# A change to a kernel

A Trainium2 kernel in raw Bass. Each change is traced through the code before it is run; then its result is given, and at the end why.

## The inputs

From the reference program:

~~~python
kernel_name = 'mk_conv_attn_hybrid_d2_conv_nchw128_r2_8d187c'
~~~

The reference program's inputs, by name, type and shape:

~~~text
x: float32 [4, 64, 32, 32]
L0_conv_gamma: float32 [64]
L0_conv_beta: float32 [64]
L0_conv_W_in: float32 [256, 64]
L0_conv_conv_w: float32 [128, 1, 4]
L0_conv_conv_b: float32 [128]
L0_conv_W_x: float32 [36, 128]
L0_conv_W_dt: float32 [128, 4]
L0_conv_b_dt: float32 [128]
L0_conv_A_log: float32 [128, 16]
L0_conv_D_skip: float32 [128]
L0_conv_W_out: float32 [64, 128]
L0_conv_W_p: float32 [64, 64]
L0_conv_b_p: float32 [64]
L0_conv_s1: float32 [1]
L0_conv_s2: float32 [1]
L1_attn_Wq: float32 [64, 64]
L1_attn_Wk: float32 [64, 64]
L1_attn_Wv: float32 [64, 64]
L1_ffn_ffn_w1: float32 [33, 19, 64, 256]
L1_ffn_ffn_b1: float32 [33, 19, 256]
L1_ffn_ffn_w2: float32 [33, 19, 256, 64]
L1_ffn_ffn_b2: float32 [33, 19, 64]
L1_ffn_wq: float32 [33, 19, 64, 64]
L1_ffn_wk: float32 [33, 19, 64, 64]
L1_ffn_wv: float32 [33, 19, 64, 64]
L1_ffn_wo: float32 [33, 19, 64, 64]
L1_ffn_attn_mask: bool [33, 19]
L1_ffn_ffn_mask: bool [33, 19]
~~~

## The kernel

This version passes the check below. Parts that the changes do not touch are left out, as marked.

~~~python
import concourse.bass as bass
from concourse import mybir
from contextlib import ExitStack
FP32 = mybir.dt.float32
BF16 = mybir.dt.bfloat16
I32 = mybir.dt.int32
U32 = mybir.dt.uint32
U8 = mybir.dt.uint8
ALU = mybir.AluOpType
ACT = mybir.ActivationFunctionType
AX = mybir.AxisListType
B, C, L = 4, 64, 1024
DI, NS, DR = 128, 16, 4
NSEQ = 2 * B
NSTEP, NOPS, HID = 33, 19, 256
XW = L + 4
HALF = 512
# ... lines 18 to 20 left out
SCALE = float(C) ** -0.5
IDN, PAIR, CEN, MEAN, CAUS, SELV, IOTA, PERM = 0, 128, 256, 384, 512, 640, 672, 744
CONSTW = PERM + C
MASKW = -(-NSTEP * NOPS // 4)
def atleast(eng, sem, value):
    if not isinstance(value, int) or value > 0:
        eng.wait_ge(sem, value)
# ... lines 28 to 30 left out
class Attention:
    GRP = T2C // 128
    def __init__(self, nc, ctx, w, causal, bufs=None):
        tag = "l1_" if causal else "ex_"
        def sb(name, shape):
            return ctx.enter_context(nc.sbuf_tensor(tag + name, shape, FP32))
        def ps(name, shape):
            return ctx.enter_context(nc.psum_tensor(tag + name, shape, FP32))
        def sem(name):
            return ctx.enter_context(nc.semaphore(tag + name))
# ... lines 41 to 54 left out
        self.turned, self.pts_dve, self.pts_act = sem("turned"), sem("pts_dve"), sem("pts_act")
# ... lines 56 to 58 left out
        for sem, count in counts:
            eng.sem_inc(sem, count)
    def prime_pe(self, pe):
        for sem, count in ((self.q_full, 4), (self.k_full, 4), (self.v_full, 4), (self.s_full, 2 * self.GRP),
                           (self.turned, 4 * self.GRP), (self.o_full, self.GRP)):
            pe.sem_inc(sem, count)
    def prime_act(self, act):
        for sem, count in ((self.q_out, 4), (self.v_act, 2), (self.p_done, 2 * self.GRP), (self.pts_act, 2 * self.GRP), (self.rb_out, self.GRP)):
            act.sem_inc(sem, count)
    def prime_dve(self, dve):
        for sem, count in ((self.k_out, 4), (self.v_dve, 2), (self.nm_done, 2 * self.GRP), (self.pts_dve, 2 * self.GRP),
                           (self.rc_done, self.GRP), (self.o_out, self.GRP)):
# ... lines 71 to 88 left out
        return sum(len(self.halves(v)) for v in range(g)) if self.causal else 2 * g
# ... lines 90 to 103 left out
    def pe_project_v(self, pe, k, src, wv, quads):
        nc = self.nc
        for m in quads:
            atleast(pe, (self.v_dve, self.v_act)[m % 2], 2 * k + m // 2)
            for j in range(4):
                g = 4 * m + j
                last = nc.tensor.matmul((self.ob, self.rb)[m % 2][:, j * 128:(j + 1) * 128],
                                        src[:, g * 128:(g + 1) * 128], wv[:, :], start=True, stop=True)
            last.then_inc(self.v_full, 1)
    def act_project(self, act, k, chunks):
        for c in chunks:
            act.wait_ge(self.q_full, 4 * k + c + 1)
            self.nc.scalar.activation(self.qt[:, c * HALF:(c + 1) * HALF], self.pt[:, 0:HALF], ACT.Copy,
                                      scale=SCALE).then_inc(self.q_out, 1)
# ... lines 118 to 132 left out
    def pe_scores(self, pe, k, g):
# ... lines 134 to 138 left out
        for a in range(0, plain, HALF):
            m = min(HALF, plain - a)
            for r in range(2):
                rows = slice(C * r, C * r + C)
                last = nc.tensor.matmul(self.s[r][:, o + a:o + a + m], self.qt[rows, g * 128:(g + 1) * 128],
# ... lines 144 to 146 left out
        if self.causal:
            for r in range(2):
                rows = slice(C * r, C * r + C)
# ... lines 150 to 154 left out
    def pe_turn(self, pe, k, g, r):
        nc = self.nc
        pe.wait_ge(self.p_done, 2 * (self.GRP * k + g) + r + 1)
        if g == 0 and r == 0 and not self.causal:
            pe.wait_ge(self.q_out, 4 * k + 4)
            pe.wait_ge(self.k_out, 4 * k + 4)
        for h, (a, m) in enumerate(self.halves(g)):
            if r == 0 and not (self.small(g) and self.small(g - 1)):
                atleast(pe, self.pts_act, self.evacs_done(k, g))
            if r == 0 and self.small(g - 1):
                atleast(pe, self.pts_dve, self.evacs_done(k, g))
            if r == 1 and self.small(g):
                atleast(pe, self.pts_act, self.evacs_done(k, g))
            if r == 1 and not self.small(g):
                pe.wait_ge(self.pts_dve, self.evacs_done(k, g) + len(self.halves(g)))
            o = self.turn_start(g, r)
            for j in range(a, a + m, 128):
                last = nc.tensor.transpose(self.pt[:, o + j:o + j + 128], self.p[g % 2][r][:, j:j + 128],
                                           self.w["cst"][:, IDN:IDN + 128])
            last.then_inc(self.turned, 1)
    def pe_values(self, pe, k, g, early=None):
        nc, p, bank = self.nc, g // 8, (self.ob, self.rb)[g % 2]
# ... lines 177 to 191 left out
        for j in range(n):
            for r in range(2):
                last = nc.tensor.matmul(bank[C * r:C * r + C, 0:128], self.vv[:, p * 8 + j, r, :],
# ... lines 195 to 225 left out
    def dve_turned(self, dve, k, g):
        for h, (a, m) in enumerate(self.halves(g)):
            dve.wait_ge(self.turned, self.turns_done(k, g, 0) + h + 1)
            atleast(dve, self.o_full, self.GRP * k + g - 1)
            self.nc.vector.tensor_copy(self.pts[g % 2][0][:, a:a + m], self.pt[:, a:a + m]).then_inc(self.pts_dve, 1)
# ... lines 231 to 270 left out
        bank = (self.ob, self.rb)[g % 2]
# ... lines 272 to 297 left out
def build_all(nc, w, inp, scr, out):
    ctx = ExitStack()
    with ctx:
        def sb(name, shape, dt=FP32):
            return ctx.enter_context(nc.sbuf_tensor(name, shape, dt))
        def ps(name, shape):
# ... lines 304 to 313 stand in the diff
        gate = [gate_all[:, i * L:(i + 1) * L] for i in range(2)]
        dt_all = sb("dt_all", [DI, 2 * L])
        dt = [dt_all[:, i * L:(i + 1) * L] for i in range(2)]
        dtu_all = sb("dtu_all", [DI, 2 * L])
        dtu = [dtu_all[:, i * L:(i + 1) * L] for i in range(2)]
        yg = [sb(f"yg_{i}", [DI, L]) for i in range(2)]
        bcs = [sb(f"bcs_{i}", [128, HALF]) for i in range(2)]
        da = [sb(f"da_{i}", [DI, L]) for i in range(NDA)]
        hh_all = sb("hh_all", [DI, NHH * L])
        hh = [hh_all[:, i * L:(i + 1) * L] for i in range(NHH)]
        hc = [sb(f"hc_{i}", [DI, L]) for i in range(NHC)]
        cc = [sb(f"cc_{i}", [DI, L]) for i in range(NCC)]
# ... lines 326 to 331 stand in the diff
        b_full, dbu_done, da_done, scan_done = sem("b_full"), sem("dbu_done"), sem("da_done"), sem("scan_done")
        pooled_done, hc_done, hc_used = sem("pooled_done"), sem("hc_done"), sem("hc_used")
        y_free, xm_done = sem("y_free"), sem("xm_done")
        px_full = [sem(f"px_full{h}") for h in range(2)]
        px_free = [sem(f"px_free{h}") for h in range(2)]
        u_done, bc_done = sem("u_done"), sem("bc_done")
# ... lines 338 to 343 stand in the diff
        ident, xs = w["cst"][:, IDN:IDN + 128], w["xs"]
        def half(h):
# ... lines 346 to 357 stand in the diff
        def full(s, piece):
            if s == 0:
                return {X: 1, DT: 2, ADD: 3}[piece]
            return 3 + 5 * (s - 1) + outs_before(s - 1) + piece
        def bc_at(s, h):
            return px[h][:, :] if s else pb[1][:, h * HALF:(h + 1) * HALF]
        def full_gate(q):
            return full(q + 1, GATE if q < LAST else X)
        def full_out(b):
            return full(2 * b + 3, ADD) + 1 if b < B - 1 else full_gate(LAST) + 1
        def freed(s):
            return 1 + 2 * (s - 1) + outs_before(s - 1) if s else 0
        def freed_out(b):
            return freed(2 * b + 3) + 2 if b < B - 1 else freed(NSEQ)
        cst = w["cst"]
        nat = gate[1][:, :].rearrange("p (s c) -> p s c", c=128)
        NCA, NCB, NBC, NO, NP_, NQ, NK, NV = range(8)
# ... lines 375 to 380 left out
        sval = sb("sval", [2, 1])
        mixed_done, wp_out = sem("mixed_done"), sem("wp_out")
        a_in, bc0_full = sem("a_in"), [sem(f"bc0_full{h}") for h in range(2)]
        stats, mv = sb("stats", [128, 2, 2, 6]), sb("mv", [128, 2, 2])
        gm, gdev, grs = sb("gm", [128, 2]), sb("gdev", [128, 2]), sb("grs", [128, 2])
        z0, zn = [dbu[p] for p in range(2)], [hh[p] for p in range(2)]
        sq, sd = [dt[1], u2[1]], [dtu[1], yg[1]]
        aff = [[hc[0], hc[1]], [dt[1], dtu[1]]]
# ... lines 389 to 399 stand in the diff
            sem("gsd_done"), sem("grs_done"), sem("z0_done"), sem("dev_done"), sem("sq_done"), sem("var_done"))
        sd_done, rs_done, zn_done, lo_set, hi_set, aff_done = (
            sem("sd_done"), sem("rs_done"), sem("zn_done"), sem("lo_set"), sem("hi_set"), sem("aff_done"))
        xs_in = [sem(f"xs_in{s}") for s in range(NSEQ)]
        late_turned, late_out, wpg_done, wp_full = sem("late_turned"), sem("late_out"), sem("wpg_done"), sem("wp_full")
        sel_done, small_done, skip_set = sem("sel_done"), sem("small_done"), sem("skip_set")
        def xs_at(s):
            return ((s % 2) * B + s // 2) * XW
        xst, vv_at = w["xst"], (B + 2) * XW
# ... lines 409 to 414 left out
        at = Attention(nc, ctx, w, True, bufs)
# ... lines 416 to 450 left out
        wa = [store[:, 128 * i:128 * i + 128] for i in range(4)]
        w1, w2 = store[:, 512:512 + HID], store[:, 768:896].rearrange("p (m c) -> p m c", m=2)
        b1, b2 = store[:, 896:898], store[:, 898:899]
        row, top, idx = store[0:1, 900:932], store[0:1, 932:940], store[0:1, 940:948].bitcast(U32)
        nxt, nxt_i, word = store[0:1, 948:949], store[0:1, 949:950].bitcast(I32), store[0:1, 952:956].bitcast(I32)
        zh = [[[t[:, m * HALF:(m + 1) * HALF] for m in range(2)] for t in pair] for pair in ((hc[1], hc[2]), (cc[2], cc[3]))]
        token = da[2][:, 0:130]
# ... lines 458 to 461 left out
        zeroed, att_loaded, hid_loaded, ffn_loaded = sem("ex_zeroed"), sem("att_loaded"), sem("hid_loaded"), sem("ffn_loaded")
        row_full, pick, word_done, word_read = sem("row_full"), sem("pick"), sem("word_done"), sem("word_read")
        wo_full, h_att, z1_full, zh_act, zh_dve, z2_full, h_ffn = (
# ... lines 465 to 471 stand in the diff
        def run(eng, attend, feed, select=None):
            word_regs = [eng.alloc_register(f"word{i}") for i in range(4)]
# ... lines 474 to 508 left out
        def pe_x(pe, s, h):
            atleast(pe, px_free[h], freed(s))
            if s == 0:
# ... lines 512 to 519 stand in the diff
        def pe_bc(pe, s, h):
            pe.wait_ge(u_done, 2 * s + h + 1)
            if s:
                pe.wait_ge(g_done, 2 * (s - 1) + h + 1)
            else:
                pe.wait_ge(turn_out, len(turns))
            nc.tensor.matmul(bc_at(s, h), w["wbc"][:, :], u2[s % 2][:, half(h)], start=True, stop=True,
                             skip_group_check=True).then_inc(px_full[h] if s else bc0_full[h], 1)
        def pe_dt(pe, s, h):
# ... lines 529 to 534 stand in the diff
            pe.wait_ge(ln_done, 2 * s + h + 1)
            nc.tensor.matmul(px[h][:, :], ident, ex[:, half(h)], start=False, stop=False, skip_group_check=True)
            nc.tensor.matmul(px[h][:, :], ident, rl[:, half(h)], start=False, stop=True,
                             skip_group_check=True).then_inc(px_full[h], 1)
        def pe_gate(pe, q, h):
            if q < LAST:
# ... lines 541 to 553 stand in the diff
                pe.wait_ge(bc_done, 2 * q + 2)
            atleast(pe, scan_done, u - 1)
            for h in range(2):
                last = nc.tensor.matmul(pb[u % 2][:, half(h)], cst[part(h), SELV + n:SELV + n + 1].broadcast_to((C, 128)),
                                        bcs[q % 2][part(h), :], start=True, stop=True)
            last.then_inc(b_full, 1)
        def pe_sum(pe, u):
# ... lines 561 to 564 left out
            for r in range(2):
                if n == 0:
                    atleast(pe, y_free, 2 * (q - 1) + r + 1)
                for t in range(2):
                    last = nc.tensor.matmul(py[part(t), half(r)], ident[part(r), part(r)], hc[u % NHC][part(r), half(t)],
                                            start=(n == 0), stop=(n == NS - 1), skip_group_check=True)
                last.then_inc(hc_used, 1)
        def pe_skip(pe, q):
            for r in range(2):
                for t in range(2):
                    nc.tensor.matmul(py[part(t), half(r)], w["dskd"][part(r), part(r)], u2[q % 2][part(r), half(t)],
                                     start=False, stop=False, skip_group_check=True)
# ... lines 577 to 582 stand in the diff
                for h in range(2):
                    at, rows = (s * B + b) * XW + 3 + h * HALF + h, slice(C * h, C * h + C)
                    to = part(b % 2)
                    nc.tensor.matmul(px[h][to, :], w["skip"][rows, s, to], xs[rows, at:at + HALF], start=(s == 0), stop=False, skip_group_check=True)
        def pe_out_late(pe, b):
            to = part(b % 2)
            for r in range(2):
                pe.wait_ge(y_free, 2 * (2 * b + 1) + r + 1)
                for s in range(2):
                    for t in range(2):
                        last = nc.tensor.matmul(px[t][to, :], w["wo"][part(t), part(r)], yg[s][part(t), half(r)],
                                                start=False, stop=(r == 1 and s == 1), skip_group_check=True)
                        if r == 1 and s == 1:
                            last.then_inc(px_full[t], 1)
# ... lines 597 to 603 left out
        WDT = len(early)
# ... lines 605 to 609 left out
        def pe_turn(pe, n):
            if n == 0:
                pe.wait_ge(scaled, 4)
            if n == 2:
                pe.wait_ge(vec_in, 16 * 6)
            if n == 3:
                pe.wait_ge(act_w_in, 16 * 8)
            if n == WDT + 1:
                pe.wait_ge(mixed_done, 7)
            atleast(pe, turn_out, n - 1)
            if n == WDT:
                pe.wait_ge(turn_out, 4)
                nc.tensor.matmul(turn_at(n), nat_x, wdtT, start=True, stop=True).then_inc(turned, 1)
                return
            src, rows, to, _ = turns[n]
            if n == len(turns) - 1:
                pe.wait_ge(s_spread, 2)
            nc.tensor.transpose(turn_at(n, to.shape), src, cst[0:rows, IDN:IDN + rows]).then_inc(turned, 1)
# ... lines 628 to 630 left out
        def pe_dev(pe, p, h):
            pe.wait_ge(z0_done, 2 * p + h + 1)
            nc.tensor.matmul(dev_at[p][h], cst[:, CEN:CEN + 128], z0[p][:, half(h)], start=True, stop=True).then_inc(dev_done, 1)
# ... lines 634 to 675 left out
        def pe_v(pe, m):
            pe.wait_ge(zq_done, 2 * (m // 2) + 2)
            for j in range(4):
                g = 4 * m + j
                last = nc.tensor.matmul(v_at[m][:, j * 128:(j + 1) * 128], zq[:, g * 128:(g + 1) * 128], w["wv1"][:, :],
# ... lines 681 to 745 left out
        def pe_hidden(pe, k, ka, c):
            pe.wait_ge(h_ffn, NCH * (k - 1) + NCH)
            pe.wait_ge(h_att, NCH * (ka - 1) + c + 1)
            for m, used in ((0, zh_act), (1, zh_dve)):
                for r in range(2):
                    pe.wait_ge(used, 2 * (NCH * k + c) + r - 1)
                    rows = slice(C * r, C * r + C)
# ... lines 753 to 756 left out
        def pe_feed(pe, k, ka, e, n, b):
            pe.wait_ge(hid_loaded, HID_LOADS * k + HID_LOADS)
            pe_hidden(pe, k, ka, 0)
            for c in range(NCH):
# ... lines 761 to 770 left out
                for m, made in ((0, zh_act), (1, zh_dve)):
                    pe.wait_ge(made, 2 * (NCH * k + c) + 2)
                    for r in range(2):
                        last = nc.tensor.matmul(py[C * r:C * r + C, col(c % 2)], w2[:, m, :], zh[c % 2][r][m],
                                                start=(m == 0), stop=(m == 1), skip_group_check=True)
                last.then_inc(z2_full, 1)
# ... lines 777 to 780 left out
        def _(pe):
            ea.prime_pe(pe)
# ... lines 783 to 795 stand in the diff
                pe_turn(pe, n)
            for h in range(2):
                pe_x(pe, 0, h)
            for n in range(WDT + 5, len(turns)):
                pe_turn(pe, n)
# ... lines 801 to 803 left out
                pe_bc(pe, 0, h)
            pe_late(pe)
# ... lines 806 to 811 stand in the diff
            pe.wait_ge(sd_done, 4)
            pe_b(pe, 0)
            for u in range(UNITS):
# ... lines 815 to 837 stand in the diff
                    pe_first_pair(pe, n)
            pe_qk(pe, 0)
            pe_first_pair(pe, NS)
            pe_sum(pe, UNITS - 3)
            pe_qk(pe, 1)
            pe_sum(pe, UNITS - 2)
            pe_scores(pe, 0)
            pe_sum(pe, UNITS - 1)
# ... lines 846 to 932 left out
        def act_one(act, s, h):
            act.wait_ge(d_read, 2 * s + h + 1)
            nc.scalar.activation(ex[:, half(h)], ex[:, half(h)], ACT.Exp, scale=-1.0).then_inc(e_done, 1)
            act.wait_ge(e_done, 2 * s + h + 1)
            nc.scalar.activation(px[h][:, :], ex[:, half(h)], ACT.Identity, bias=w["mone"][:, :], scale=-1.0).then_inc(one_done, 1)
        def act_ln(act, s, h):
            act.wait_ge(lost_done, 2 * s + h + 1)
            nc.scalar.activation(px[h][:, :], px[h][:, :], ACT.Ln, scale=-1.0).then_inc(ln_done, 1)
        def act_dt_out(act, s, h):
            act.wait_ge(px_full[h], full(s, ADD))
            atleast(act, scan_done, NS * (s - 1))
            if s == 1:
                for v in (4, 6):
                    act.wait_ge(xs_in[v], 32)
            nc.scalar.activation(dt[s % 2][:, half(h)], px[h][:, :], ACT.Copy).then_inc(dt_done, 1)
        def act_gate(act, q, h):
            act.wait_ge(px_full[h], full_gate(q))
            atleast(act, y_free, 2 * (q - 2) + h + 1)
            nc.scalar.activation(gate[q % 2][:, half(h)], px[h][:, :], ACT.Silu).then_inc(g_done, 1)
        def act_exp(act, u):
            if u >= UNITS:
                return
            q, n = divmod(u, NS)
            if n == 0:
                act.wait_ge(dt_done, 2 * q + 2)
            if pooled(u):
                if u == 1:
                    act.wait_ge(bc_done, 2)
# ... lines 961 to 972 stand in the diff
            nc.scalar.activation(w["xm2"][r:r + C, at:at + HALF], px[h][r:r + C, :], ACT.Copy).then_inc(xm_done, 1)
            act.wait_ge(xm_done, 2 * b + h + 1)
            act.sem_inc(px_free[h], 1)
# ... lines 976 to 981 left out
        def act_mid_exp(act, call, c):
            act.wait_ge(ln_sd, nth(call, c) + 1)
            nc.scalar.activation(sd_at(c), sd_at(c), ACT.Exp, scale=-0.5).then_inc(ln_rs, 1)
# ... lines 985 to 989 left out
        def act_q(act, c):
            act.wait_ge(at.q_full, c + 1)
            nc.scalar.activation(at.qt[:, col(c)], qk[c][0], ACT.Copy, scale=SCALE).then_inc(at.q_out, 1)
        def act_v(act, m):
            act.wait_ge(at.v_full, m + 1)
            nc.scalar.activation(at.values(m), v_at[m].rearrange("p (g c) -> p g c", c=C), ACT.Copy).then_inc(at.v_act, 1)
# ... lines 996 to 1056 left out
        def _(act):
# ... lines 1058 to 1078 left out
            def group(p):
# ... lines 1080 to 1082 left out
                nc.scalar.activation(grs[:, p:p + 1], gdev[:, p:p + 1], ACT.Exp, scale=-0.5).then_inc(grs_done, 1)
            def raised(h):
                act.wait_ge(zn_done, h + 1)
                if h == 0:
                    act.wait_ge(turn_out, 3)
                    act.wait_ge(pad_set, 1)
                nc.scalar.activation(xs[C:128, 4 + h * HALF:4 + (h + 1) * HALF], zn[0][0:C, half(h)], ACT.Identity,
                                     bias=w["bet"][0:C, :], scale=w["gam"][0:C, :]).then_inc(hi_set, 1)
# ... lines 1091 to 1106 left out
            for piece in (act_dt, act_one, act_bc, act_ln):
                for h in range(2):
# ... lines 1109 to 1114 stand in the diff
            for h in range(2):
                act_dt_out(act, 0, h)
            act.wait_ge(small_done, 1)
# ... lines 1118 to 1144 stand in the diff
                act_q(act, c)
            for r in range(2):
                at.act_exp(act, 0, 0, r)
            for h in range(2):
                act_out(act, B - 1, h)
# ... lines 1150 to 1206 left out
        def dve_dtu(dve, s, h):
            dve.wait_ge(dt_done, 2 * s + h + 1)
            if s >= 2:
                dve.wait_ge(pooled_done, NP * (s - 1))
            if s == 1:
                for v in (5, 7):
                    dve.wait_ge(xs_in[v], 32)
            nc.vector.tensor_tensor(dtu[s % 2][:, half(h)], px[h][:, :], u2[s % 2][:, half(h)], ALU.mult).then_inc(dtu_done, 1)
            dve.wait_ge(dtu_done, 2 * s + h + 1)
            dve.sem_inc(px_free[h], 1)
        def dve_unit(dve, u):
            q, n = divmod(u, NS)
            if n == 0:
                dve.wait_ge(dtu_done, 2 * q + 2)
            if pooled(u):
# ... lines 1222 to 1232 stand in the diff
                                         ALU.mult, ALU.add).then_inc(scan_done, 1)
        def dve_y(dve, q):
            for h in range(2):
                dve.wait_ge(hc_used, 2 * NS * (q + 1) - 1 + h)
# ... lines 1237 to 1239 left out
                nc.vector.tensor_tensor(yg[q % 2][:, half(h)], py[:, half(h)], gate[q % 2][:, half(h)], ALU.mult).then_inc(y_free, 1)
        def dve_turned(dve, n):
            to, by = (w["wdt"][:, :], 1.0) if n == WDT else turns[n][2:]
            dve.wait_ge(turned, n + 1)
            nc.vector.tensor_scalar(to, turn_at(n, to.shape), by, None, ALU.mult).then_inc(turn_out, 1)
        def dve_stats(dve, p):
            dve.wait_ge(x_in[p], 16)
            for h in range(2):
                nc.vector.bn_stats(stats[:, p, h, :], w["xst"][:, p * L + h * HALF:p * L + (h + 1) * HALF]).then_inc(stats_done, 1)
            dve.wait_ge(stats_done, 2 * p + 2)
            nc.vector.bn_aggr(mv[:, p, :], stats[:, p, :, :].rearrange("p h s -> p (h s)")).then_inc(aggr_done, 1)
        def dve_group(dve, p):
            here = slice(p, p + 1)
            dve.wait_ge(pair_done, p + 1)
            nc.vector.tensor_tensor(gdev[:, here], mv[:, p, 0:1], pg[p][:, 0:1], ALU.subtract).then_inc(gn_chain, 1)
            nc.vector.tensor_copy(gm[:, here], pg[p][:, 0:1]).then_inc(gn_chain, 1)
            dve.wait_ge(gn_chain, 3 * p + 1)
            nc.vector.scalar_tensor_tensor(gdev[:, here], gdev[:, here], gdev[:, here], pg[p][:, 1:2], ALU.mult, ALU.add).then_inc(gn_chain, 1)
        def dve_normed(dve, p, h):
            dve.wait_ge(grs_done, p + 1)
            dve.wait_ge(gn_chain, 3 * p + 3)
            at = p * L + h * HALF
            nc.vector.tensor_scalar(z0[p][:, half(h)], w["xst"][:, at:at + HALF], gm[:, p:p + 1], grs[:, p:p + 1],
                                    ALU.subtract, ALU.mult).then_inc(z0_done, 1)
# ... lines 1264 to 1279 left out
        def dve_t1(dve, c):
            dve.wait_ge(ln_rs, nth(IN, c) + 1)
            dve.wait_ge(map_full, c + 1)
            nc.vector.tensor_tensor(mid[c], mid[c], sd_at(c), ALU.mult).then_inc(za_done, 1)
            dve.wait_ge(za_done, c + 1)
            nc.vector.scalar_tensor_tensor(t1[:, col(c)], mid[c], w["bp"][:, :], xst[:, col(c)], ALU.add, ALU.add).then_inc(t1_done, 1)
        def dve_zq(dve, c):
# ... lines 1287 to 1289 left out
            nc.vector.tensor_tensor(zq[:, col(c)], mid[c], sd_at(c), ALU.mult).then_inc(zq_done, 1)
# ... lines 1291 to 1302 left out
        def finish(dve, g):
            here, temp = slice(g * 128, g * 128 + 128), o[:, (g % 8) * 128:(g % 8) * 128 + 128]
# ... lines 1305 to 1311 stand in the diff
                dve.wait_ge(row_full, 1)
                nc.vector.tensor_copy(row[:, 0:NOPS], px[0][0:1, 256:256 + NOPS]).then_inc(pick, 1)
# ... lines 1314 to 1316 left out
        def dve_h(dve, c):
            dve.wait_ge(ln_rs, LN3 + c + 1)
            nc.vector.tensor_tensor(hn[:, col(c)], last_dev[c], last_sd(c), ALU.mult).then_inc(h_att, 1)
# ... lines 1320 to 1383 left out
        @block.vector
        def _(dve):
# ... lines 1386 to 1403 stand in the diff
                dve_zn(dve, 0, h)
                dve_lowered(dve, h)
            for n in range(WDT + 1, WDT + 5):
                dve_turned(dve, n)
            for n in range(WDT + 5, len(turns)):
                dve_turned(dve, n)
# ... lines 1410 to 1413 left out
            nc.vector.tensor_tensor(w["bp"][:, :], w["vcol"][:, 0, 5:6], pb[0][:, 128:129], ALU.add).then_inc(wp_out, 1)
            dve.wait_ge(a_exp, 1)
            nc.vector.tensor_scalar(w["aneg"][:, :], w["aneg"][:, :], -1.0, None, ALU.mult).then_inc(small_done, 1)
# ... lines 1417 to 1422 left out
            for u in range(UNITS):
                q, n = divmod(u, NS)
                if n == LAG and q > 0:
                    dve_y(dve, q - 1)
# ... lines 1427 to 1435 stand in the diff
            for c in range(2):
                dve_k(dve, c)
# ... lines 1438 to 1440 left out
            dve_y(dve, LAST)
            at.dve_turned(dve, 0, 0)
# ... lines 1443 to 1515 left out
        def pool_codes(pool):
            n = NSTEP * NOPS
            for h in range(2):
                pool.wait_ge(px_full[h], full_out(B - 1))
            nc.gpsimd.memset(w["code"][:, n:], 1000.0).then_inc(code_chain, 1)
            pool.wait_ge(mask_in, 32)
            pool.wait_ge(y_free, 2 * NSEQ)
            nc.gpsimd.tensor_copy(flags[:, :, :], mask_words.bitcast(U8).rearrange("a (i b) -> a i b", i=2)[:, :, 0:n]).then_inc(code_chain, 1)
            pool.wait_ge(code_chain, 2)
            nc.gpsimd.tensor_scalar(flags[:, 1, :], flags[:, 1, :], 2.0, None, ALU.mult).then_inc(code_chain, 1)
# ... lines 1526 to 1528 left out
            nc.gpsimd.tensor_scalar(flags[:, 1, :], flags[:, 0, :], 0.0, 1000.0, ALU.is_equal, ALU.mult).then_inc(code_chain, 1)
# ... lines 1530 to 1532 left out
            nc.gpsimd.tensor_tensor(w["code"][:, 0:n].rearrange("a (b o) -> a b o", o=NOPS),
                                    flags[:, 0, :].rearrange("a (b o) -> a b o", o=NOPS),
                                    cst[0:1, IOTA:IOTA + NSTEP].unsqueeze(2).broadcast_to((1, NSTEP, NOPS)), ALU.add).then_inc(code_chain, 1)
        @block.gpsimd
# ... lines 1537 to 1544 stand in the diff
                s = slice(C * r, C * r + C)
                for slot, name in ((NP_, "W_p"), (NQ, "Wq"), (NK, "Wk"), (NV, "Wv")):
                    pool.dma_start(nat[s, slot, s], inp[name]).then_inc(late_in, 16)
            nc.gpsimd.memset(svec, 1.0).then_inc(s_spread, 1)
            nc.gpsimd.memset(xs[:, :].rearrange("p (s t) -> p s t", t=XW)[:, :, 0:4], 0.0).then_inc(pad_set, 1)
# ... lines 1550 to 1552 left out
            for slot, lo, hi in ((0, 3, 2), (1, 1, 0)):
                for part, tap in ((0, lo), (1, hi)):
                    nc.gpsimd.tensor_scalar(nat2[:, slot, C * part:C * part + C].rearrange("p (y x) -> p y x", y=8), shuffled(win[:, 0, :]),
                                            conv_w[:, tap:tap + 1], None, ALU.mult).then_inc(mixed_done, 1)
# ... lines 1557 to 1562 left out
            pool.wait_ge(s_spread, 1)
            nc.gpsimd.tensor_scalar(svec, svec, sval[:, :], None, ALU.mult).then_inc(s_spread, 1)
            pool.wait_ge(cst_in, 16)
            def affine(p, kind):
                if kind and p == 0:
                    pool.wait_ge(turn_out, WDT + 5)
                pool.wait_ge(zn_done, 2 * p + 2)
                nc.gpsimd.tensor_scalar(aff[p][kind][:, :], zn[p][:, :], w["vcol"][:, kind, 3:4], w["vcol"][:, kind, 4:5],
                                        ALU.mult, ALU.add).then_inc(aff_done, 1)
            affine(0, 1)
            affine(0, 0)
            pool.wait_ge(turn_out, len(turns))
            for k in range(2):
                rows = slice(C * k, C * k + C)
                for i, at in ((0, IDN + C * k), (1, PERM)):
                    for r in range(2):
                        nc.gpsimd.tensor_scalar(w["skip"][rows, i, C * r:C * r + C], cst[rows, at:at + C],
                                                w["scol"][rows, i:i + 1], None, ALU.mult).then_inc(skip_set, 1)
                pool.wait_ge(skip_set, 4 * k + 4)
            nc.gpsimd.tensor_scalar(w["dskd"][:, :], cst[:, IDN:IDN + 128], w["dsk"][:, :], None, ALU.mult).then_inc(sel_done, 1)
# ... lines 1583 to 1586 left out
            for u in range(UNITS):
                pool_drive(pool, u + 2)
                pool_hc(pool, u)
# ... lines 1590 to 1596 stand in the diff
                pool_sum(pool, c)
                if c < NCH - 1:
# ... lines 1599 to 1603 left out
        def sp_attend(sp, k, kf, e, n):
            settle(sp, wo_full, NCH * k, passed)
            for i, name in enumerate(("wq", "wk", "wv", "wo")):
                src = inp[name].rearrange("b o i j -> i (b o) j")[:, bass.ds(e, 1), :].rearrange("i a j -> i (a j)")
                for r in range(2):
                    s = slice(C * r, C * r + C)
                    sp.dma_start(wa[i][s, s], src).then_inc(att_loaded, 16)
# ... lines 1611 to 1646 left out
        def _(sp):
# ... lines 1648 to 1659 left out
            def spread(s):
                b, kind = s // 2, s % 2
                p, rows = b // 2, slice(C * (b % 2), C * (b % 2) + C)
# ... lines 1663 to 1705 left out
        at = 0
# ... lines 1707 to 1727 left out
    same = (r[:, None] // C == r[None, :] // C)
# ... lines 1729 to 1753 left out
~~~

## The check

Each version is built for the chip and then run in the instruction-level simulator with its race detector on. The run must end, and the outputs must be finite and agree with the reference within bounds. A version can fail by a data race, a semaphore race, a deadlock, NaN or inf, wrong values, a read of memory that it has not written, or a refusal by the build. The simulator fills memory that was never written with NaN and refuses most reads of bytes that still belong to an earlier tile.

## Change 1, to the kernel above

~~~diff
--- before.py
+++ after.py
@@ -304,10 +304,10 @@
             return ctx.enter_context(nc.psum_tensor(name, shape, FP32))
         def sem(name):
             return ctx.enter_context(nc.semaphore(name))
-        POOLED = (1, 4, 6, 8, 10, 12, 14)
-        NP = len(POOLED)
+        POOLED, CROSSED = ((1, 3, 6, 8, 11, 13), (1, 3, 5, 8, 10, 13)), ((5, 10, 15), (6, 11, 15))
+        NP = len(POOLED[0])
         NHH, NHC, NCC, NDA, NDB, LAG = 4, 3, 4, 3, 2, 3
-        LAST, UNITS, SKIP_AT, AHEAD = NSEQ - 1, NS * NSEQ, 8, 1
+        LAST, UNITS, SKIP_AT = NSEQ - 1, NS * NSEQ, 8
         u2_all = sb("u2_all", [DI, 2 * L])
         u2 = [u2_all[:, i * L:(i + 1) * L] for i in range(2)]
         gate_all = sb("gate_all", [DI, 2 * L])
@@ -326,6 +326,7 @@
         bb = [sb(f"bb_{i}", [DI, L]) for i in range(2 if NP else 0)]
         dbu = [sb(f"dbu_{i}", [DI, L]) for i in range(NDB if NP else 0)]
         ex, rl = sb("ex", [DI, L]), sb("rl", [DI, L])
+        dtu_t, cross, b_t = sb("dtu_t", [128, L]), sb("cross", [128, L]), sb("b_t", [128, 2, L // 128, NS])
         pb = [ps(f"pb_{i}", [DI, L]) for i in range(2)]
         px = [ps(f"px_{h}", [128, HALF]) for h in range(2)]
         py = ps("py", [DI, L])
@@ -338,6 +339,8 @@
         g_done, d_read, e_done, one_done, lost_done, ln_done, dt_done, dtu_done = (
             sem("g_done"), sem("d_read"), sem("e_done"), sem("one_done"), sem("lost_done"),
             sem("ln_done"), sem("dt_done"), sem("dtu_done"))
+        dtu_turned, dtu_t_done, b_turned, b_t_done = sem("dtu_turned"), sem("dtu_t_done"), sem("b_turned"), sem("b_t_done")
+        cross_done, cross_full = sem("cross_done"), sem("cross_full")
         scr_in = sem("scr_in")
         c_in = [sem(f"c_in{i}") for i in range(NCC)]
         bb_in = [sem(f"bb_in{i}") for i in range(2)]
@@ -346,12 +349,24 @@
             return slice(h * HALF, (h + 1) * HALF)
         def part(r):
             return slice(C * r, C * r + C)
+        def shifted(q):
+            return 1 if q == 0 or (q % 2 and q < LAST) else 0
         def pooled(u):
-            return u % NS in POOLED
+            return u % NS in POOLED[shifted(u // NS)]
         def pool_count(u):
-            return NP * (u // NS) + sum(1 for n in POOLED if n < u % NS)
+            return NP * (u // NS) + sum(1 for n in POOLED[shifted(u // NS)] if n < u % NS)
+        def crossed(u):
+            return u % NS in CROSSED[shifted(u // NS)]
+        def cross_count(u):
+            return len(CROSSED[0]) * (u // NS) + sum(1 for n in CROSSED[shifted(u // NS)] if n < u % NS)
+        def cross_step(u):
+            return u - (3 if u % NS == NS - 1 and shifted(u // NS) else 2)
+        def da_count(u):
+            return u - pool_count(u)
         def own_count(u):
-            return u - pool_count(u)
+            return da_count(u) - cross_count(u)
+        def block_at(j):
+            return slice(128 * j, 128 * j + 128)
         def outs_before(q):
             return max(0, (q - 1) // 2)
         X, GATE, BC, DT, ADD = range(1, 6)
@@ -389,11 +404,11 @@
         dev_at = [[t[:, h * HALF:(h + 1) * HALF] for h in range(2)] for t in (pb[0], py)]
         var_at = [[px[h][:, :] for h in range(2)], [pb[0][:, h * HALF:(h + 1) * HALF] for h in range(2)]]
         pg = [dev_at[p][0][:, 0:2] for p in range(2)]
-        ones_set, pad_set, nat_set = sem("ones_set"), sem("pad_set"), sem("nat_set")
+        ones_set, pad_set = sem("ones_set"), sem("pad_set")
         cst_in, win_in, vec_in, act_w_in, late_in, s_in = (
             sem("cst_in"), sem("win_in"), sem("vec_in"), sem("act_w_in"), sem("late_in"), sem("s_in"))
         x_in = [sem(f"x_in{p}") for p in range(2)]
-        scaled, turned, turn_out, s_spread, vec_used = sem("scaled"), sem("turned"), sem("turn_out"), sem("s_spread"), sem("vec_used")
+        scaled, turned, turn_out, s_spread = sem("scaled"), sem("turned"), sem("turn_out"), sem("s_spread")
         a_exp, stats_done, aggr_done, pair_done, gn_chain = (
             sem("a_exp"), sem("stats_done"), sem("aggr_done"), sem("pair_done"), sem("gn_chain"))
         gsd_done, grs_done, z0_done, dev_done, sq_done, var_done = (
@@ -465,7 +480,7 @@
             sem("wo_full"), sem("h_att"), sem("z1_full"), sem("zh_act"), sem("zh_dve"), sem("z2_full"), sem("h_ffn"))
         fin_done, fin_last, first_stored, stored, passed = (
             sem("fin_done"), sem("fin_last"), sem("first_stored"), sem("stored"), sem("passed"))
-        token_done, token_set = sem("token_done"), sem("token_set")
+        token_done = sem("token_done")
         ATT_LOADS, HID_LOADS, FFN_LOADS = 8 * 16, 3 * 16, 3 * 16
         RUNS = (4, 3, 3)
         PICK = 9
@@ -512,8 +527,10 @@
                 pe.wait_ge(lo_set, h + 1)
                 pe.wait_ge(hi_set, h + 1)
                 pe.wait_ge(rs_done, h + 1)
-            elif h == 0:
-                pe.wait_ge(xs_in[s], 32)
+            else:
+                if h == 0:
+                    pe.wait_ge(xs_in[s], 32)
+                pe.wait_ge(dtu_t_done, 2 * (s - 1) + h + 1)
             at = xs_at(s) + h * HALF
             nc.tensor.matmul(px[h][:, :], w["wca"][:, s % 2, :], xs[:, at + 3:at + 3 + HALF], start=True, stop=False)
             nc.tensor.matmul(px[h][:, :], w["wcb"][:, s % 2, :], xs[:, at + 1:at + 1 + HALF], start=False, stop=True).then_inc(px_full[h], 1)
@@ -529,6 +546,8 @@
             pe.wait_ge(u_done, 2 * s + h + 1)
             if s:
                 pe.wait_ge(px_free[h], freed(s) + 1)
+                if h == 1:
+                    pe.wait_ge(b_t_done, s + 1)
             nc.tensor.matmul(px[h][:, :], w["wdt"][:, :], u2[s % 2][:, half(h)], start=True, stop=False,
                              skip_group_check=True).then_inc(px_full[h], 1)
         def pe_dt_add(pe, s, h):
@@ -541,13 +560,39 @@
                 pe.wait_ge(u_done, 2 * (q + 1) + h + 1)
             else:
                 pe.wait_ge(px_free[h], freed(NSEQ))
+                pe.wait_ge(dtu_t_done, 2 * q + h + 1)
             rows = part(h)
             for t in range(2):
                 at = xs_at(q) + t * HALF + 3 + h
                 last = nc.tensor.matmul(px[h][part(t), :], w["wg"][rows, q % 2, rows], xs[rows, at:at + HALF], start=True, stop=True)
             last.then_inc(px_full[h], 1)
+        def b_turned_at(s):
+            return (px[1] if s else pb[1])[:, 0:HALF]
+        def pe_b_t(pe, s):
+            if s:
+                pe.wait_ge(px_free[1], freed(s) + 1)
+            else:
+                pe.wait_ge(bc_done, 2)
+            for j in range(4):
+                last = nc.tensor.transpose(b_turned_at(s)[:, block_at(j)], bcs[s % 2][:, block_at(j)], ident)
+            last.then_inc(b_turned, 1)
+        def pe_dtu_t(pe, s):
+            for h in range(2):
+                pe.wait_ge(px_free[h], freed(s) + 2 if s else 1)
+                for j in range(4):
+                    last = nc.tensor.transpose(px[h][:, block_at(j)], dtu[s % 2][:, block_at(4 * h + j)], ident)
+                last.then_inc(dtu_turned, 1)
+        def pe_cross(pe, u):
+            atleast(pe, scan_done, u - 1)
+            pe.wait_ge(cross_done, cross_count(u) + 1)
+            for j in range(8):
+                last = nc.tensor.transpose(pb[u % 2][:, block_at(j)], cross[:, block_at(j)], ident)
+            last.then_inc(cross_full, 1)
         def pe_b(pe, u):
             if u >= UNITS or pooled(u):
+                return
+            if crossed(u):
+                pe_cross(pe, u)
                 return
             q, n = divmod(u, NS)
             if n == 0:
@@ -577,6 +622,8 @@
         def pe_out_early(pe, b):
             for h in range(2):
                 pe.wait_ge(px_free[h], freed_out(b))
+                if b < B - 1:
+                    pe.wait_ge(dtu_t_done, 2 * (2 * b + 3) + h + 1)
                 if b == B - 1:
                     pe.wait_ge(g_done, 2 * LAST + h + 1)
             for s in range(2):
@@ -783,13 +830,15 @@
             ea.prime(pe, (wo_full, NCH), (z1_full, 4 * NCH), (z2_full, NCH))
             pe.wait_ge(cst_in, 16)
             pe_pair(pe, 0)
-            for n in range(WDT + 1):
+            for h in range(2):
+                pe_dev(pe, 0, h)
+            for n in range(2):
                 pe_turn(pe, n)
-            for h in range(2):
-                pe_dev(pe, 0, h)
             pe_pair(pe, 1)
             for h in range(2):
                 pe_var(pe, 0, h)
+            for n in range(2, WDT + 1):
+                pe_turn(pe, n)
             for h in range(2):
                 pe_dev(pe, 1, h)
             for n in range(WDT + 1, WDT + 5):
@@ -806,6 +855,7 @@
             pe_wp(pe)
             for h in range(2):
                 pe_var(pe, 1, h)
+            pe_b_t(pe, 0)
             for h in range(2):
                 pe_dt_add(pe, 0, h)
             pe.wait_ge(sel_done, 1)
@@ -815,23 +865,28 @@
                 q, n = divmod(u, NS)
                 pe_b(pe, u + 1)
                 pe_sum(pe, u - LAG)
+                o = shifted(q)
+                if u == 0:
+                    pe_dtu_t(pe, 0)
                 for h in range(2):
                     if q < LAST:
-                        if n == 0:
+                        if n == o:
                             pe_x(pe, q + 1, h)
-                        if n == 3:
+                        if n == 3 + o:
                             pe_bc(pe, q + 1, h)
-                        if n == 5:
+                        if n == 5 + o and h == 0:
+                            pe_b_t(pe, q + 1)
+                        if n == 5 + h + o:
                             pe_dt(pe, q + 1, h)
-                        if n == 8 + h:
+                        if n == 10 + h + o:
                             pe_dt_add(pe, q + 1, h)
-                    if n == 1:
+                        if n == 13 + o and h == 0:
+                            pe_dtu_t(pe, q + 1)
+                    if n == 1 + o:
                         pe_gate(pe, q, h)
-                    if q % 2 == 0 and q > 0:
-                        if n == 13 and h == 0:
-                            pe_out_early(pe, q // 2 - 1)
-                        if n == 14 and h == 0:
-                            pe_out_late(pe, q // 2 - 1)
+                    if q % 2 == 0 and q > 0 and n == 15 and h == 0:
+                        pe_out_early(pe, q // 2 - 1)
+                        pe_out_late(pe, q // 2 - 1)
                     if n == 5 and h == 0:
                         pe_skip(pe, q)
                 if q == LAST:
@@ -961,12 +1016,28 @@
                 atleast(act, scan_done, u - 1)
                 to = pb[u % 2]
             else:
-                k = own_count(u)
+                k = da_count(u)
                 if k >= NDA:
-                    behind = next(v for v in range(u - NDA, -1, -1) if not pooled(v) and own_count(v) == k - NDA)
+                    behind = next(v for v in range(u - NDA, -1, -1) if not pooled(v) and da_count(v) == k - NDA)
                     act.wait_ge(scan_done, behind + 1)
                 to = da[k % NDA]
             nc.scalar.activation(to[:, :], dt[q % 2][:, :], ACT.Exp, scale=w["aneg"][:, n:n + 1]).then_inc(da_done, 1)
+        def act_dtu_t(act, s):
+            atleast(act, cross_done, cross_count(NS * s))
+            for h in range(2):
+                act.wait_ge(dtu_turned, 2 * s + h + 1)
+                nc.scalar.activation(dtu_t[:, half(h)], px[h][:, :], ACT.Copy).then_inc(dtu_t_done, 1)
+        def act_b_t(act, s):
+            act.wait_ge(b_turned, s + 1)
+            nc.scalar.activation(b_t[:, s % 2, :, :], b_turned_at(s).rearrange("p (j r) -> p j r", r=C)[:, :, 0:NS], ACT.Copy).then_inc(b_t_done, 1)
+        def act_cross(act, u):
+            q, n = divmod(u, NS)
+            act.wait_ge(b_t_done, q + 1)
+            act.wait_ge(dtu_t_done, 2 * q + 2)
+            atleast(act, cross_full, cross_count(u))
+            for j in range(8):
+                last = nc.scalar.activation(cross[:, block_at(j)], dtu_t[:, block_at(j)], ACT.Copy, scale=b_t[:, q % 2, 2 * (j % 4) + j // 4, n:n + 1])
+            last.then_inc(cross_done, 1)
         def act_out(act, b, h):
             act.wait_ge(px_full[h], full_out(b))
             r, at = C * (b % 2), (b // 2) * L + h * HALF
@@ -1109,6 +1180,7 @@
                     piece(act, 0, h)
             for h in range(2):
                 log(1, h)
+            act_b_t(act, 0)
             act.preload_act_table_set("exp_and_others")
             for h in range(2):
                 inverse(1, h)
@@ -1118,27 +1190,37 @@
             act_exp(act, 0)
             for u in range(UNITS):
                 q, n = divmod(u, NS)
-                if u == 0 or n != AHEAD + 1:
+                o = shifted(q)
+                if n != 2 + o:
                     act_exp(act, u + 1)
-                if n == AHEAD:
+                if n == 1 + o:
                     act_exp(act, u + 2)
+                if u == 0:
+                    act_dtu_t(act, 0)
                 for h in range(2):
+                    if q % 2 and q > 1 and n == 0:
+                        act_out(act, q // 2 - 1, h)
                     if q < LAST:
-                        if n == 1:
+                        if n == 1 + o:
                             act_x(act, q + 1, h)
-                        if n == 4:
+                        if n == 4 + o:
                             act_bc(act, q + 1, h)
-                        if n == 6 + h:
+                        if n == 6 + o and h == 0:
+                            act_b_t(act, q + 1)
+                        if n == 6 + h + o:
                             act_dt(act, q + 1, h)
                             act_one(act, q + 1, h)
-                        if n == 8:
+                        if n == 9 + o:
                             act_ln(act, q + 1, h)
-                        if n == 9 + h:
+                        if n == 11 + h + o:
                             act_dt_out(act, q + 1, h)
-                    if n == 2:
+                        if n == 14 + o and h == 0:
+                            act_dtu_t(act, q + 1)
+                    if n == 2 + o:
                         act_gate(act, q, h)
-                    if q % 2 == 0 and q > 0 and n == 15:
-                        act_out(act, q // 2 - 1, h)
+                for v in range(u + 2, u + 4):
+                    if v < UNITS and crossed(v) and cross_step(v) == u:
+                        act_cross(act, v)
                 if q == LAST:
                     act_first_pair(act, n)
             for c in range(2):
@@ -1222,11 +1304,14 @@
                 dve.wait_ge(pooled_done, pool_count(u) + 1)
                 decay, drive = pb[u % 2], dbu[pool_count(u) % NDB]
             else:
-                k = own_count(u)
-                dve.wait_ge(b_full, k + 1)
-                nc.vector.tensor_tensor(pb[u % 2][:, :], pb[u % 2][:, :], dtu[q % 2][:, :], ALU.mult).then_inc(dbu_done, 1)
-                dve.wait_ge(dbu_done, k + 1)
-                decay, drive = da[k % NDA], pb[u % 2]
+                if crossed(u):
+                    dve.wait_ge(cross_full, cross_count(u) + 1)
+                else:
+                    k = own_count(u)
+                    dve.wait_ge(b_full, k + 1)
+                    nc.vector.tensor_tensor(pb[u % 2][:, :], pb[u % 2][:, :], dtu[q % 2][:, :], ALU.mult).then_inc(dbu_done, 1)
+                    dve.wait_ge(dbu_done, k + 1)
+                decay, drive = da[da_count(u) % NDA], pb[u % 2]
             dve.wait_ge(da_done, u + 1)
             atleast(dve, hc_done, u - NHH + 1)
             nc.vector.tensor_tensor_scan(hh[u % NHH][:, :], decay[:, :], drive[:, :], 0.0,
@@ -1305,7 +1390,7 @@
             if g == 6:
                 dve.wait_ge(at.rb_out, g + 1)
                 dve.wait_ge(token_done, 3)
-                dve.wait_ge(token_set, 1)
+                dve.wait_ge(zeroed, len(wa) + 1)
                 nc.vector.tensor_tensor(token[:, 0:1], px[0][:, 256:257], token[:, 129:130], ALU.mult).then_inc(token_done, 1)
             if g == 8:
                 dve.wait_ge(at.rb_out, g + 1)
@@ -1386,18 +1471,20 @@
             ea.prime_dve(dve)
             ea.prime(dve, (h_ffn, NCH), (zh_dve, 2 * NCH))
             dve_stats(dve, 0)
+            dve_group(dve, 0)
+            for h in range(2):
+                dve_normed(dve, 0, h)
             dve.wait_ge(win_in, 16 * 3)
             for slot, lo, hi in ((NCA, 3, 2), (NCB, 1, 0)):
                 for part, tap in ((0, lo), (1, hi)):
                     nc.vector.tensor_scalar(nat[:, slot, C * part:C * part + C], win[:, 0, :],
                                             conv_w[:, tap:tap + 1], None, ALU.mult).then_inc(scaled, 1)
-            dve_group(dve, 0)
             dve_stats(dve, 1)
-            for h in range(2):
-                dve_normed(dve, 0, h)
-            for n in range(WDT + 1):
+            for n in range(2):
                 dve_turned(dve, n)
             dve_group(dve, 1)
+            for n in range(2, WDT + 1):
+                dve_turned(dve, n)
             for h in range(2):
                 dve_normed(dve, 1, h)
             for h in range(2):
@@ -1427,9 +1514,9 @@
                 dve_unit(dve, u)
                 for h in range(2):
                     if q < LAST:
-                        if n == 7 + h:
+                        if n == 7 + h + shifted(q):
                             dve_lost(dve, q + 1, h)
-                        if n == 9 + h:
+                        if n == 11 + h + shifted(q):
                             dve_dtu(dve, q + 1, h)
                 if q == LAST:
                     dve_first_pair(dve, n)
@@ -1537,8 +1624,8 @@
         def _(pool):
             nc.gpsimd.memset(w["eps"][:, :], EPS).then_inc(ones_set, 1)
             nc.gpsimd.memset(w["mone"][:, :], -1.0).then_inc(ones_set, 1)
-            nc.gpsimd.memset(nat[:, NP_:NV + 1, :], 0.0).then_inc(nat_set, 1)
-            pool.wait_ge(nat_set, 1)
+            nc.gpsimd.memset(nat[:, NP_:NV + 1, :], 0.0).then_inc(ones_set, 1)
+            pool.wait_ge(ones_set, 3)
             for i, name in ((0, "s1"), (1, "s2")):
                 pool.dma_start(sval[i:i + 1, :], inp[name].rearrange("(a c) -> a c", a=1)).then_inc(s_in, 16)
             for r in range(2):
@@ -1590,7 +1677,7 @@
             pool.wait_ge(hc_used, 2 * UNITS)
             for t in wa:
                 nc.gpsimd.memset(t, 0.0).then_inc(zeroed, 1)
-            nc.gpsimd.memset(token[:, 0:128], 0.0).then_inc(token_set, 1)
+            nc.gpsimd.memset(token[:, 0:128], 0.0).then_inc(zeroed, 1)
             pool_codes(pool)
             for c in range(NCH):
                 pool.wait_ge(h_att, c + 1)
~~~

### Trace

1. Hunks in order.
- Constants: `POOLED` becomes two tuples, `CROSSED` is new, `NP` goes 7→6, `AHEAD` is removed.
- New SBUF `dtu_t`, `cross` [128,1024], `b_t` [128,2,8,16].
- Six new semaphores: `dtu_turned`, `dtu_t_done`, `b_turned`, `b_t_done`, `cross_done`, `cross_full`.
- Helpers `shifted`, `crossed`, `cross_count`, `cross_step`, `da_count`, `own_count`, `block_at`.
- `nat_set`, `vec_used`, `token_set` are dropped.
- `pe_x`, `pe_dt`, `pe_gate`, `pe_out_early` gain waits.
- New `pe_b_t`, `pe_dtu_t`, `pe_cross` transposes into `px`, `pb`.
- PE and DVE prologues are reordered; `pe_b_t(0)` and `act_b_t(0)` are added.
- PE, ACT and DVE loop steps move by `o = shifted(q)`.
- `act_exp` uses `da_count`; new `act_dtu_t`, `act_b_t`, `act_cross`.
- `dve_unit` gets a crossed branch.
- The token memset increments `zeroed`; the `nat` memset increments `ones_set`.

2. Space. SBUF grows by 4+4+1 = 9 KiB per partition; the total cannot be formed, since many allocations are left out. No PSUM is added. Semaphores: six added, three removed, net +3. The folding of `nat_set` and `token_set` into other semaphores shows a budget being watched; the total count is not printed.

3. Values. `pe_b` broadcasts row n of `bcs[part(h)]` to time half h, so `bcs[64h+r, t]` holds state r at time 512h+t. Transposing block j gives column 64h+r at partition t'. The rearrange `(j r)` with r=64 gives index 2j+h, the 128-block at time 512h+128j. `dtu_t` block J covers time 128J, so h=J//4, j=J%4, index `2 * (j % 4) + j // 4`. It agrees. That `SELV+n` selects row n rests on the constant table, which is left out. Operands: fp32 transposes SBUF→PSUM of 128 columns, and an SBUF [128,1] `scale`; all legal.

4. Is `px_full` numbering kept? PE order for even q (o=0): X at 0, GATE 1, BC 3, DT 5/6, ADD 10/11, out at 15. For q=2, s=3: `full_out(0) = full(3,ADD)+1`, and the out follows ADD. The new transposes increment other semaphores. `px_free`: `act_out(0)` moves to q=3, n=0, and `pe_x(4)` at n=1 waits `freed(4)=1+6+1=8`. `act_out` runs ahead of `act_x(4)` on ACT, and its own `px_full` wait needs only PE q=2 n=15. No cycle. For q=7 (o=0) there is no `pe_x`; `pe_gate` waits `freed(8)=1+14+3=18`, met by `act_out(2)` at n=0.

5. `pe_b_t(s)` overwrites `px[1]` after `px_free[1] >= freed(s)+1`, the same count that `pe_dt` uses for the BC read. It reads all of `bcs[s%2]`: is half 0 written? `pe_b_t` waits only on `px_free[1]`. `act_bc` runs h=0 then h=1 on ACT; its body is left out. The visible `act_out` waits `xm_done >= 2b+h+1` before `sem_inc(px_free[h])`, a count that for h=1 covers both halves; whether `act_bc` follows that with `bc_done` is not printed. For s=0 the wait is `bc_done >= 2`. `pe_dt` h=1 waits `b_t_done >= s+1` before overwriting `px[1]`. Is `pb[1]` free for s=0? `act_exp(1)` writes `pb[1]` (unit 1 pooled) after `act_b_t(0)` read it on ACT. Between them `act_exp(0)` waits `dt_done >= 2`, whose increments come from later ACT activations; the Trainium skill, page PSUM — Partial Sum Buffer, gives ScalarE's queue as strict FIFO. PE's own transposes completed at `b_turned`. Closed on that chain.

6. `pe_dtu_t(s)` waits `px_free[h] >= freed(s)+2`, raised by `dve_dtu` after `dtu_done`, which follows `dt_done`. Both readers of `px[h]` and the writer of `dtu` are finished. For s=0 the value is 1, the first free. Next writers of `px[h]`: `pe_x(s+1)` waits `dtu_t_done >= 2s+h+1`; `pe_out_early(b)` waits `2(2b+3)+h+1`, s=3 giving 7/8; `pe_gate(LAST)` waits 15/16. The write of `dtu[s%2]` two sequences later follows `dt_done`, after `pe_x`, after `dtu_t_done`. Ordered.

7. `dtu_t` reuse: `act_dtu_t(s)` waits `cross_done >= 3s`. All three `act_cross` of sequence s−1 must come earlier on ACT. Unshifted: unit 15 has step 13, `act_dtu_t` at 14. Shifted: unit 15 has step 12, `act_dtu_t` at 15. Good. For q=0, `act_dtu_t(0)` sits at u=0, the first cross (unit 6) at step 4. `range(u+2,u+4)` covers steps of 2 and 3. `b_t[s%2]` is rewritten two sequences on, after that same `cross_done` wait.

8. `cross` and `pb`. `act_cross` waits `cross_full >= cross_count(u)` before rewriting. `pe_cross(u)` waits `scan_done >= u-1`, so scan u−2, the last user of `pb[u%2]`, is done. Unit 5: ACT step 3, PE step 4. `act_cross(15)` at step 12 (shifted) needs `cross_full` of unit 11, issued at PE step 10. Fine. `own_count`: 16−6−3 = 7 per sequence on PE and DVE alike. `pooled` and `crossed` are disjoint in both tuples. `da_count` is used on both ACT and DVE; `behind` searches from u−3 downward, and a unit with count k−3 lies at least three back.

9. Cycles at the loop tail, o=0. PE 11 `pe_dt_add` h=1 → ACT 12 `act_dt_out` h=1 → DVE 12 `dve_dtu` h=1 (after scan 12) → PE 13 `pe_dtu_t`. DVE unit 12 needs `pe_b(12)` (PE 11) and `act_exp(12)` (ACT 11). ACT 14 `act_dtu_t`; PE 15 `pe_out_early` waits it. `pe_cross(15)` at PE 14 needs ACT 13. With o=1: `dve_dtu` h=1 at DVE 13, `pe_dtu_t` PE 14, `act_dtu_t` ACT 15, after `act_exp(u+1)`, which needs `dt_done` from ACT 13. `pe_b(15)` precedes `pe_dtu_t` at PE 14. At u=0: `pe_b(1)` returns, `pe_dtu_t(0)` needs the prologue `dve_dtu(0)`, which is left out; ACT u=0 runs `act_exp(1)` then `act_dtu_t(0)`; `pe_x(1)` at n=1. `act_exp` coverage: skip at n=2+o, extra at n=1+o, in order. `act_ln` 9+o follows `dve_lost` 7/8+o, which follows `act_one` 6/7+o. No cycle.

10. Prologue. PE: pair0, dev0, turns 0-1, pair1, var0, turns 2..WDT, dev1. DVE: stats0, group0, normed0, scaled, stats1, turned 0-1, group1, turned 2.., normed1. Turn 2 waits `turn_out >= 1`; `dve_group(1)` needs only pair1, issued before turn 2. No cycle. `turn_at` is left out, so whether turn banks overlap `dev_at[0]` (`pb[0]`) or `pg[1]` (`py`) cannot be settled; turns 0-1 now run while `dev_at[0]` is live, and turns 2.. while `px` holds `var_at[0]`.

11. Merged semaphores. `ones_set` now has a third Pool increment, and the Pool wait is 3. Other waiters on `ones_set` are left out; a wait of 2 would now be met by the first two of three increments from one engine. `zeroed`: `finish` waits `len(wa)+1 = 5`, all five memsets; the other waiter on `zeroed` is left out. `vec_used` is dropped with no printed use.

12. No printed line yields a fault. Open risks, ranked: a partial wait on `zeroed` or `ones_set`, bank overlap of `turn_at` in the prologue, the +3 semaphores or +9 KiB. The riskiest new access is the transpose into `px[h]` in `pe_dtu_t` and its evacuation, closed by `pe.wait_ge(dtu_t_done, 2 * (s - 1) + h + 1)`. A pass is expected.

Verdict before the run: it passes the check (chance of passing: 66 in 100).

### Result

The version passed the check. It also gave the right result on a Trainium2 chip.

## Why change 1 passed

A near version failed with a data race:

~~~text
PsumBankConflict: PSUM bank conflict (core 0): PE WRITE(pb_1) and the earlier PE WRITE(pb_1) both use PSUM bank 2, partitions 0-31, and nothing orders them: the earlier instruction is PE instruction #41 and engine PE is only synchronized with PE instructions through #35. PSUM collision: two Tensor Engine matmuls from different row tiles (stationary operands at SBUF partitions 0 and 64, tiling mode 32x128) write the same PSUM bank quadrant (partitions 0-127 and 0-127) without ordering. The PE array runs different row tiles of one tiling mode concurrently; on trn2 this is NRT error 1004 (PSUM_COLLISION) at 4 or more fp32 columns per matmul and silently wrong sums at 1-2 columns.
[cut]
~~~

From that version to this one:

~~~diff
--- before.py
+++ after.py
@@ -568,5 +568,5 @@
             last.then_inc(px_full[h], 1)
         def b_turned_at(s):
-            return (px[1] if s else pb[1])[:, 0:256].rearrange("p (j r) -> p j r", r=32)
+            return (px[1] if s else pb[1])[:, 0:HALF]
         def pe_b_t(pe, s):
             if s:
@@ -574,7 +574,6 @@
             else:
                 pe.wait_ge(bc_done, 2)
-            for j in range(8):
-                rows = slice(C * (j // 4), C * (j // 4) + 32)
-                last = nc.tensor.transpose(b_turned_at(s)[:, j, :], bcs[s % 2][rows, block_at(j % 4)], cst[rows, IDN + rows.start:IDN + rows.stop])
+            for j in range(4):
+                last = nc.tensor.transpose(b_turned_at(s)[:, block_at(j)], bcs[s % 2][:, block_at(j)], ident)
             last.then_inc(b_turned, 1)
         def pe_dtu_t(pe, s):
@@ -1025,4 +1024,5 @@
             nc.scalar.activation(to[:, :], dt[q % 2][:, :], ACT.Exp, scale=w["aneg"][:, n:n + 1]).then_inc(da_done, 1)
         def act_dtu_t(act, s):
+            atleast(act, cross_done, cross_count(NS * s))
             for h in range(2):
                 act.wait_ge(dtu_turned, 2 * s + h + 1)
@@ -1030,5 +1030,5 @@
         def act_b_t(act, s):
             act.wait_ge(b_turned, s + 1)
-            nc.scalar.activation(b_t[:, s % 2, :, :], b_turned_at(s)[:, :, 0:NS], ACT.Copy).then_inc(b_t_done, 1)
+            nc.scalar.activation(b_t[:, s % 2, :, :], b_turned_at(s).rearrange("p (j r) -> p j r", r=C)[:, :, 0:NS], ACT.Copy).then_inc(b_t_done, 1)
         def act_cross(act, u):
             q, n = divmod(u, NS)
@@ -1037,5 +1037,5 @@
             atleast(act, cross_full, cross_count(u))
             for j in range(8):
-                last = nc.scalar.activation(cross[:, block_at(j)], dtu_t[:, block_at(j)], ACT.Copy, scale=b_t[:, q % 2, j, n:n + 1])
+                last = nc.scalar.activation(cross[:, block_at(j)], dtu_t[:, block_at(j)], ACT.Copy, scale=b_t[:, q % 2, 2 * (j % 4) + j // 4, n:n + 1])
             last.then_inc(cross_done, 1)
         def act_out(act, b, h):
~~~

The weakest place is `pe_b_t`, where several PE transposes land in one PSUM bank with no wait between them. They are safe because each is `transpose(b_turned_at(s)[:, block_at(j)], bcs[s % 2][:, block_at(j)], ident)`. Its inputs span all 128 partitions from partition 0, so the four writes (4 × 128 fp32 columns, one 2 KiB bank) come from one row tile.

The near version cut the input into 32-row pieces with `rows = slice(C * (j // 4), C * (j // 4) + 32)`. Pieces j = 0..3 start at partition 0 and j = 4..7 at partition 64. All eight write columns `0:256` of one tile, inside one bank, with no wait between the two groups. The message names `pb_1`, operands at partitions 0 and 64 and tiling mode 32x128. That fits `pe_b_t(pe, 0)`, where `b_turned_at` picks `pb[1]`; the pair is likely one transpose from each group.

The rule is in the Trainium skill, page PSUM — Partial Sum Buffer: different row tiles may not use one bank at the same time, software must order them, and the chip raises error 1004 at four or more fp32 columns. The message agrees, and these writes had 32 columns. The other new transposes, in `pe_dtu_t` and `pe_cross`, also take full-partition inputs with `ident`.

The trace in hindsight. Steps 4 to 9 decided it by closing the new waits; their semaphore counts recount correctly. The trace missed the risk that the near run exposed: steps 3 and 5 never asked whether the transposes of `pe_b_t` share a row tile, and step 12 ranked `pe_dtu_t` as riskiest.

Step 4's "even q (o=0)" is false for q = 0, where `shifted(0)` returns 1.

Steps 2, 3, 5, 9, 10 and 11 rested partly on left-out lines. The pass settles them for the check: the +9 KiB and +3 semaphores were built, and no race was reported on `bcs`, `turn_at`, `ones_set` or `zeroed`.

To carry over. When a change adds PE matmuls or transposes that write one PSUM bank with no wait between them, check the start partition and row count of each one's inputs. Pieces from different row tiles of one tiling mode that would write the same PSUM bank quadrant need a separate bank or quadrant, or a wait or an explicit drain between them; full 128-partition inputs keep them in one tile.
